# A change to a kernel

A Trainium2 kernel in raw Bass. Each change is traced through the code before it is run; then its result is given, and at the end why.

## The inputs

From the reference program:

~~~python
kernel_name = 'mk_metaformer_d1_conv_nhwc128_2e5e94'
_drawn_inputs = setup_inputs
def setup_inputs(seed: int = 0):
    np.random.seed(seed)
    _w = jnp.asarray
    def _rec_inputs():
        import jax
        import jax.numpy as jnp
        _gk = jax.random.key(seed)
        x = -0.000125 + 0.9999 * jax.random.normal(jax.random.fold_in(_gk, 1), (16, 128, 128, 128), jnp.float32)
        return x
    x = _rec_inputs()
    def _L0_conv_setup():
        import jax, jax.numpy as jnp
        import numpy as np
        DIM = 128
        WS = 4
        NUM_HEADS = 4
        key = jax.random.key(seed)
        k1, k2, k3, k4 = jax.random.split(key, 4)
        x = jax.random.normal(k1, (16, 128, 128, DIM), dtype=jnp.float32)
        w_qkv = jax.random.normal(k2, (DIM, 3 * DIM), dtype=jnp.float32) * (1.0 / np.sqrt(DIM))
        w_proj = jax.random.normal(k3, (DIM, DIM), dtype=jnp.float32) * (1.0 / np.sqrt(DIM))
        b_proj = jax.random.normal(k4, (DIM,), dtype=jnp.float32) * 0.01
        return {'x': x, 'w_qkv': w_qkv, 'w_proj': w_proj, 'b_proj': b_proj}
    _L0_conv_all = _L0_conv_setup()
    _L0_conv_in = {k: v for k, v in _L0_conv_all.items() if k in ('w_qkv', 'w_proj', 'b_proj', )}
    del _L0_conv_all
    def _L0_ffn_setup():
        import jax, jax.numpy as jnp
        import numpy as np
        B, S, D, E, H, O, K = (512, 2048, 128, 64, 512, 128, 8)
        key = jax.random.key(seed)
        k0, k1, k2, k3 = jax.random.split(key, 4)
        x = jax.random.normal(k0, (B, S, D), dtype=jnp.float32)
        gate_w = jax.random.normal(k1, (E, D), dtype=jnp.float32) * (1.0 / np.sqrt(D))
        gate_b = jnp.zeros((E,), dtype=jnp.float32)
        weight1 = jax.random.uniform(k2, (E, D + 1, H), dtype=jnp.float32, minval=-1.0, maxval=1.0) * (1.0 / np.sqrt(D + 1))
        weight2 = jax.random.uniform(k3, (E, H + 1, O), dtype=jnp.float32, minval=-1.0, maxval=1.0) * (1.0 / np.sqrt(H + 1))
        return {'x': x, 'gate_w': gate_w, 'gate_b': gate_b, 'weight1': weight1, 'weight2': weight2}
    _L0_ffn_all = _L0_ffn_setup()
    _L0_ffn_in = {k: v for k, v in _L0_ffn_all.items() if k in ('gate_w', 'gate_b', 'weight1', 'weight2', )}
    del _L0_ffn_all
    return {
        "x": x,
        "L0_conv_w_qkv": _L0_conv_in["w_qkv"],
        "L0_conv_w_proj": _L0_conv_in["w_proj"],
        "L0_conv_b_proj": _L0_conv_in["b_proj"],
        "L0_ffn_gate_w": _L0_ffn_in["gate_w"],
        "L0_ffn_gate_b": _L0_ffn_in["gate_b"],
        "L0_ffn_weight1": _L0_ffn_in["weight1"],
        "L0_ffn_weight2": _L0_ffn_in["weight2"],
    }
def setup_inputs(seed=0):
    import zlib
    import numpy as np
    out = dict(_drawn_inputs(seed))
    spreads = {'L0_ffn_gate_b': (0.0, 0.1)}
    factors = {'L0_conv_b_proj': 5.889,
     'L0_ffn_gate_w': 8.0,
     'L0_ffn_weight1': 8.0,
     'L0_ffn_weight2': 8.0}
    for name, (base, spread) in spreads.items():
        noise = np.random.default_rng([zlib.crc32(name.encode()), seed]).standard_normal(out[name].shape)
        drawn = base * np.exp(spread * noise) if base else spread * noise
        out[name] = jnp.asarray(drawn.astype(out[name].dtype))
    for name, factor in factors.items():
        out[name] = (out[name] * factor).astype(out[name].dtype)
    return out
~~~

## The kernel

This version passes the check below. Parts that the changes do not touch are left out, as marked.

~~~python
from contextlib import ExitStack
import concourse.bass as bass
from concourse import mybir
F32 = mybir.dt.float32
BF16 = mybir.dt.bfloat16
U32 = mybir.dt.uint32
ALU = mybir.AluOpType
ACT = mybir.ActivationFunctionType
X = mybir.AxisListType.X
P = 128
MASKED = -1e30
XT, QKV, SC, SM, PT, PV, ADD, LN2, GATE = 1, 2, 3, 4, 5, 6, 7, 8, 9
def metaformer_layer(nc, x, w_qkv, w_proj, b_proj, gate_w, gate_b, weight1, weight2, out):
    B, HH, WW, C = x.shape
    E, _, HID = weight1.shape
    HEADS = 4
    HD = C // HEADS
    J = 4
    BT = P * J
    S = HH * WW
    NBLK = B * S // BT
    CH = 8
    NCH = NBLK // CH
    QCH = NCH // B
    G = BT // 32
    K8 = 8
    PAIRS = B // 2
    NE = E // 8
    RING = 16
    SCALE = float(HD) ** -0.5
    assert C == P and E == 64 and HID == 4 * P and BT == 4 * WW and NBLK == CH * NCH
    x_blk = x.rearrange("b h w c -> (b h w) c").rearrange("(n p j) c -> n p (j c)", p=P, j=J)
    out_rows = out.rearrange("b h w c -> (b h w) c")
    out_blk = out_rows.rearrange("(n p j) c -> n p (j c)", p=P, j=J)
    expert_dram = nc.dram_tensor("expert_rows", (B, E, C), F32, kind="Internal").ap()
    ctx = ExitStack()
    with ctx:
        def sb(name, shape, dt=F32):
            return ctx.enter_context(nc.sbuf_tensor(name, shape, dt))
        def sem(name):
            return ctx.enter_context(nc.semaphore(name))
        arena_a = sb("arena_a", [P, 8192])
        arena_b = sb("arena_b", [P, 8192])
        arena_c = sb("arena_c", [P, 4096])
        arena_d = sb("arena_d", [P, 2048])
        xin = [arena_d[:, 512 * i:512 * i + 512] for i in range(4)]
# ... lines 47 to 52 left out
        kT = [arena_b[:, 7168 + 512 * i:7680 + 512 * i] for i in range(2)]
        v = [arena_c[:, 512 * i:512 * i + 512] for i in range(4)]
        pr = [arena_c[:, 2048 + 512 * i:2560 + 512 * i] for i in range(2)]
        pT = [arena_c[:, 3072 + 512 * i:3584 + 512 * i] for i in range(2)]
        gathered = arena_a[:, :].rearrange("p (n c) -> p n c", c=C)
        wsel = arena_b[:, :].rearrange("p (b n) -> p b n", b=PAIRS)
        onehot = arena_c[:, :].rearrange("p (n m) -> p n m", m=64)
        oT = [sb(f"oT{i}", [P, 512]) for i in range(2)]
        tn = [sb(f"tn{i}", [P, 512]) for i in range(2)]
        tnT = [sb(f"tnT{i}", [P, 512]) for i in range(2)]
        logits = sb("logits", [P, CH * 256])
        early = sb("early", [P, 1024])
# ... lines 65 to 69 left out
        gb2 = sb("gb2", [P, 1])
        ident = sb("ident", [P, P])
        mask_q = sb("mask_q", [P, P], BF16)
        mask_k = sb("mask_k", [P, 512], BF16)
# ... lines 74 to 93 left out
        sums = sb("sums", [P, NCH])
        b1_in = sb("b1_in", [E, HID])
        b1T = sb("b1T", [P, J, E])
        b2_sb = sb("b2_sb", [P, C])
        w1r = sb("w1r", [P, RING, HID])
        w2r = sb("w2r", [P, RING, HID])
        bank = [ctx.enter_context(nc.psum_tensor(f"bank{i}", [P, 512], F32)) for i in range(8)]
        ps_x, ps_q, ps_k, ps_v, ps_s, ps_o, ps_y, ps_t = bank
# ... lines 102 to 154 left out
        chunk_summed = sem("chunk_summed")
        w1_loaded = [sem(f"w1_loaded{i}") for i in range(RING)]
        w2_loaded = [sem(f"w2_loaded{i}") for i in range(RING)]
        biases_loaded = sem("biases_loaded")
        def slots(eng, step):
            for n in range(2 * CH):
                step(n, n % CH, lambda k, n=n: 0 <= n - k < NBLK, None)
            with eng.Fori(0, NCH - 2) as c:
                for u in range(CH):
                    step(CH * c + (2 * CH + u), u, lambda k: True, c)
            for n in range(NBLK, NBLK + CH + 6):
                step(n, n % CH, lambda k, n=n: 0 <= n - k < NBLK, n // CH - 2)
        def wait_uses(eng, s, n, u, k, ring, per, more=0):
            b = n - k
            if isinstance(b, int):
                if b // ring + 1 + more > 0:
                    eng.wait_ge(s[b % ring], per * (b // ring + 1 + more))
            else:
                off = 2 * CH + u - k
                c8 = n - (2 * CH + u)
                eng.wait_ge(s[off % ring], c8 * (per // ring) + per * (off // ring + 1 + more))
        def after(eng, s, value):
            if not isinstance(value, int) or value > 0:
                eng.wait_ge(s, value)
        def grouped(ap):
            return ap.rearrange("p (a g w) -> p a g w", a=16, w=2)
        def windows(ap):
            return ap.rearrange("p (g a w) -> p a g w", a=16, w=2)
        main = nc.Block()
        with main as block:
            @block.sync
            def _(sp):
# ... lines 187 to 194 left out
                for b in range(2):
                    sp.dma_start(xin[b], x_blk[b]).then_inc(x_loaded[b], 16)
                sp.dma_start(b1_in[:, :], weight1[:, C, :]).then_inc(biases_loaded, 16)
                for h in range(2):
                    sp.dma_start(b2_sb[64 * h:64 * h + 64, :], weight2[:, HID, :]).then_inc(biases_loaded, 16)
                sp.wait_ge(zeroed, 5)
                def step(n, u, has, chunk):
# ... lines 202 to 226 left out
                with sp.Fori(0, NCH - 3) as c:
                    for u in range(CH):
                        step(CH * c + (2 * CH + u), u, lambda k: True, None)
                for n in range(NBLK - CH, NBLK + CH):
                    step(n, n % CH, lambda k, n=n: 0 <= n - k < NBLK, None)
                    e = n - (NBLK - CH)
                    sp.dma_start(w1r[:, e, :], weight1[e, 0:C, :]).then_inc(w1_loaded[e], 16)
                    sp.dma_start(w2r[:, e, :], weight2[e, 0:HID, :].rearrange("(p a) o -> p (a o)", a=J))\
                      .then_inc(w2_loaded[e], 16)
                for i in range(8):
                    sp.wait_ge(stored[i], 16 * (NBLK // 8))
            @block.gpsimd
            def _(pool):
                pool.memset(ident[:, :], 0.0).then_inc(ident_zero, 1)
                pool.memset(arena_a[:, 4096:8192], 0.0).then_inc(zeroed, 1)
                pool.memset(arena_b[:, 0:4096], 0.0).then_inc(zeroed, 1)
# ... lines 243 to 245 left out
                pool.wait_ge(ident_zero, 1)
                pool.affine_select(out=ident[:, :], in_=ident[:, :], compare_op=ALU.not_equal, fill=1.0,
                                   base=0, pattern=[[-1, P]], channel_multiplier=1).then_inc(consts_set, 1)
                pool.wait_ge(consts_set, 4)
# ... lines 250 to 293 left out
            def _(pe):
                pe.wait_ge(consts_set, 4)
                pe.wait_ge(consts_loaded, 96)
                pe.transpose(ps_t[:, 0:E], gw_in[:, :], ident[0:E, 0:E]).then_inc(gw_turned, 1)
                pe.wait_ge(gwT_ready, 1)
                pe.wait_ge(biases_loaded, 48)
                for a in range(J):
                    ins = pe.transpose(ps_x[:, E * a:E * a + E], b1_in[:, a::J], ident[0:E, 0:E])
                ins.then_inc(gw_turned, 1)
                pe.wait_ge(gwT_ready, 2)
                pe.wait_ge(zeroed, 5)
                def step(n, u, has, chunk):
                    if has(QKV):
                        i = (u - QKV) % 2
                        pe.wait_ge(xnT_ready, n - QKV + 1)
                        after(pe, kT_ready, n - QKV)
                        pe.matmul(ps_k[:, :], w_sb[:, C:2 * C], xnT[i][:, :], start=True, stop=True)\
                          .then_inc(k_done, 1)
                    if has(XT):
                        pe.wait_ge(xn_ready, n - XT + 1)
                        after(pe, xnT_ready, n - XT)
                        for j in range(J):
                            ins = pe.transpose(ps_x[:, P * j:P * j + P], xn[(u - XT) % 2][:, P * j:P * j + P],
                                               ident[:, :])
                        ins.then_inc(x_turned, 1)
                    if has(QKV):
                        i = (u - QKV) % 2
                        after(pe, qT_ready, n - QKV)
                        pe.matmul(ps_q[:, :], w_sb[:, 0:C], xnT[i][:, :], start=True, stop=True)\
                          .then_inc(q_done, 1)
                    if has(GATE):
                        pe.wait_ge(tn_ready, n - GATE + 1)
                        after(pe, l_ready, n - GATE)
                        for j in range(J):
                            ins = pe.transpose(ps_t[:, P * j:P * j + P], tn[(u - GATE) % 2][:, P * j:P * j + P],
                                               ident[:, :])
                        ins.then_inc(t_turned, 1)
                    if has(PV):
# ... lines 332 to 336 left out
                        for t in range(J):
                            for h in range(HEADS):
                                m = P * t + HD * h
                                ins = pe.matmul(ps_o[HD * h:HD * h + HD, P * t:P * t + P], vv[:, m:m + HD],
                                                pb[:, :, m:m + 32], start=True, stop=True)
                        ins.then_inc(pv_done, 1)
                    if has(QKV):
                        i = (u - QKV) % 2
                        after(pe, v_ready, n - QKV)
                        for t in range(J):
                            ins = pe.matmul(ps_v[:, P * t:P * t + P], xnT[i][:, P * t:P * t + P],
                                            w_sb[:, 2 * C:3 * C], start=True, stop=True)
                        ins.then_inc(v_done, 1)
                    if has(SC):
# ... lines 351 to 353 left out
                        after(pe, shifted, n - SC)
                        pe.matmul(ps_s[:, :], mask_q[:, :], mask_k[:, :], start=True, stop=False,
                                  skip_group_check=True)
                        kk = kbd[i].rearrange("p (h m) -> p h m", h=HEADS)
                        for t in range(J):
                            for g in range(4):
                                m = 32 * (4 * t + g)
                                ins = pe.matmul(ps_s[32 * g:32 * g + 32, P * t:P * t + P], qT[i][:, m:m + 32],
                                                kk[:, :, m:m + 32], start=False, stop=(t == 3),
                                                skip_group_check=True)
                        ins.then_inc(scored, 1)
                    if has(PV):
                        pe.wait_ge(oT_ready, n - PV + 1)
                        after(pe, t_ready, n - PV)
                        for j in range(J):
                            ins = pe.matmul(ps_y[:, P * j:P * j + P], oT[(u - PV) % 2][:, P * j:P * j + P],
                                            wp_sb[:, :], start=True, stop=True)
                        ins.then_inc(y_done, 1)
                    if has(GATE):
                        pe.wait_ge(tnT_ready, n - GATE + 1)
                        for hf in range(2):
                            ins = pe.matmul(ps_t[64 * hf:64 * hf + 64, 0:256], gwT[:, :],
                                            tnT[(u - GATE) % 2][:, 256 * hf:256 * hf + 256], start=True, stop=True)
                        ins.then_inc(gate_done, 1)
                slots(pe, step)
            @block.scalar
            def _(act):
                act.wait_ge(consts_set, 4)
                nc.scalar.activation(early[:, 0:1], ident[:, 0:1], ACT.Exp).then_inc(exp_primed, 1)
                act.wait_ge(exp_primed, 1)
                act.sem_inc(chunk_summed, 1)
                act.wait_ge(gw_turned, 1)
                nc.scalar.activation(gwT[:, :], ps_t[:, 0:E], ACT.Copy).then_inc(gwT_ready, 1)
                act.wait_ge(gw_turned, 2)
                nc.scalar.activation(b1T[:, :, :], ps_x[:, 0:J * E].rearrange("p (a e) -> p a e", a=J), ACT.Copy)\
                    .then_inc(gwT_ready, 1)
                act.wait_ge(gwT_ready, 2)
                def step(n, u, has, chunk):
# ... lines 392 to 401 left out
                    if has(QKV):
                        i = (u - QKV) % 2
                        act.wait_ge(k_done, n - QKV + 1)
                        if has(QKV + 2):
                            wait_uses(act, kbd_moved, n, u, QKV + 2, 2, 64)
                        nc.scalar.activation(kT[i], ps_k[:, :], ACT.Copy).then_inc(kT_ready, 1)
                    if has(XT):
                        act.wait_ge(x_turned, n - XT + 1)
                        if has(XT + 2):
                            act.wait_ge(v_done, n - XT - 2 + 1)
                        nc.scalar.activation(windows(xnT[(u - XT) % 2]), grouped(ps_x[:, :]), ACT.Copy)\
                            .then_inc(xnT_ready, 1)
                    if has(SM):
# ... lines 415 to 417 left out
                    if has(QKV):
                        i = (u - QKV) % 2
                        act.wait_ge(q_done, n - QKV + 1)
                        if has(QKV + 2):
                            act.wait_ge(scored, n - QKV - 2 + 1)
                        nc.scalar.activation(qT[i], ps_q[:, :], ACT.Copy).then_inc(qT_ready, 1)
                    if has(GATE):
                        act.wait_ge(t_turned, n - GATE + 1)
                        if has(GATE + 2):
                            act.wait_ge(gate_done, n - GATE - 2 + 1)
                        nc.scalar.activation(
                            tnT[(u - GATE) % 2][:, :].rearrange("c (f p a) -> c a f p", f=2, a=2),
                            ps_t[:, :].rearrange("c (a f p) -> c a f p", a=2, f=2), ACT.Copy).then_inc(tnT_ready, 1)
                    if has(PV):
                        act.wait_ge(pv_done, n - PV + 1)
                        if has(PV + 2):
                            act.wait_ge(y_done, n - PV - 2 + 1)
                        nc.scalar.activation(grouped(oT[(u - PV) % 2][:, :]), windows(ps_o[:, :]), ACT.Copy)\
                            .then_inc(oT_ready, 1)
                    if has(QKV):
                        act.wait_ge(v_done, n - QKV + 1)
                        if has(QKV + 4):
                            act.wait_ge(pv_done, n - QKV - 4 + 1)
                        nc.scalar.activation(v[(u - QKV) % 4], ps_v[:, :], ACT.Copy).then_inc(v_ready, 1)
                    if has(0):
                        i = u % 2
# ... lines 444 to 451 left out
                    if u == 7 and has(GATE + 6):
                        act.wait_ge(l_ready, n - GATE - 3 + 1)
                        if chunk is not None:
                            act.wait_ge(chunk_summed, chunk + 2)
                        nc.scalar.activation(logits[:, 0:1024], early[:, :], ACT.Copy).then_inc(early_copied, 1)
                    if u == 5 and chunk is not None:
                        act.wait_ge(negm_ready, chunk + 1)
# ... lines 459 to 554 left out
                            dve.wait_ge(tn_ready, n - LN2 - 2 + 1)
                        dve.scalar_tensor_tensor(out=nmr[i][:, lo:hi], in0=mean2[i][:, lo:hi], scalar=-0.5,
                                                 in1=rstd[i][:, lo:hi], op0=ALU.mult, op1=ALU.mult)\
                           .then_inc(nmr_ready, 1)
                    if u == 1 and chunk is not None:
                        dve.max(v8[:, :], logits[:, :]).then_inc(v8_ready, 1)
                    if u == 4 and chunk is not None:
                        dve.wait_ge(v8_ready, chunk + 1)
                        dve.wait_ge(chunk_summed, chunk + 1)
                        dve.tensor_scalar(negm[:, :], v8[:, 0:1], -1.0, None, ALU.mult).then_inc(negm_ready, 1)
                        dve.max_index(i8[:, :], v8[:, :], logits[:, :]).then_inc(i8_ready, 1)
                        dve.tensor_copy(vals[:, bass.ds(8 * chunk, 8)], v8[:, :])
                        dve.wait_ge(i8_ready, chunk + 1)
                        dve.tensor_scalar(toks[:, bass.ds(8 * chunk, 8)], i8[:, :], 2.0, half[:, 0:1],
                                          ALU.mult, ALU.add).then_inc(chunk_kept, 1)
                slots(dve, step)
        cand_v, cand_t = (arena_d[:, 512 * i:512 * i + 512].rearrange("p (b f m) -> p b f m", b=PAIRS, f=2)
                          for i in range(2))
        cand_s = sb("cand_s", [P, PAIRS, 2, 4])
        chunk_base = arena_b[:, 0:NCH * K8].rearrange("p (c k) -> p c k", k=K8)
        iota64 = sb("iota64", [P, 64])
        earlier = arena_d[:, 1024:2048]
        top_m = sb("top_m", [P, PAIRS])
        rel_m = sb("rel_m", [P, PAIRS, 8])
        den = sb("den", [P, PAIRS])
        rden = sb("rden", [P, PAIRS])
        top_v = sb("top_v", [P, PAIRS, K8])
        top_i = sb("top_i", [P, PAIRS, K8], U32)
        top_f = sb("top_f", [P, 64])
        top_p = sb("top_p", [P, 64])
        tokf = sb("tokf", [P, 64])
        toku = sb("toku", [P, 64], U32)
        twice = sb("twice", [P, 64])
        put_f = sb("put_f", [P, 64])
        put_u = sb("put_u", [P, 64], U32)
        g_raw = sb("g_raw", [P, 64, 6])
        g_mv = sb("g_mv", [P, 64, 2])
        g_var = sb("g_var", [P, 64])
        g_rstd = sb("g_rstd", [P, 64])
        g_coef = sb("g_coef", [P, 64])
        g_mean = sb("g_mean", [P, 64])
        g_off = sb("g_off", [P, PAIRS])
        TOKENS_AT = {1: (3,), 3: (4,), 5: (5,), 7: (6,)}
        STATS = (0, 1, 2), (3, 4, 5), (6, 7)
        pooled = tn[0], tn[1]
        pooledT = arena_c[:, 1024:2048].rearrange("p (b r e) -> p b r e", r=2, e=E)
        hid = oT
        tok_rows = logits[:, 0:1024], logits[:, 1024:2048]
        hits = early
        outs = [arena_c[:, 2048 + 512 * i:2560 + 512 * i].rearrange("p (a o) -> p a o", a=J) for i in range(2)]
        expert_out = arena_c[:, 0:1024].rearrange("p (b c) -> p b c", c=C)
        spare = sb("spare", [P, 1])
        tail_consts = sem("tail_consts")
        based = sem("based")
        cands_moved = sem("cands_moved")
        d_step = sem("d_step")
        m_shift = sem("m_shift")
        m_exp = sem("m_exp")
        v_shift = sem("v_shift")
        v_exp = sem("v_exp")
        toku_ready = sem("toku_ready")
        gathers_in = [sem(f"gathers_in{b}") for b in range(PAIRS)]
        h_copied = sem("h_copied")
        g_var_ready = sem("g_var_ready")
        g_rstd_ready = sem("g_rstd_ready")
        pooled_ready = sem("pooled_ready")
        pooled_turned = sem("pooled_turned")
        pooledT_ready = sem("pooledT_ready")
        h_done = sem("h_done")
        h_biased = sem("h_biased")
        h_ready = sem("h_ready")
        o_done = sem("o_done")
        o_copied = sem("o_copied")
        o_stored = [sem(f"o_stored{i}") for i in range(2)]
        eo_loaded = sem("eo_loaded")
        eo_ready = sem("eo_ready")
        tokr_done = sem("tokr_done")
        tokr_copied = sem("tokr_copied")
        tokr_used = sem("tokr_used")
        wsel_ready = sem("wsel_ready")
        put_ready = sem("put_ready")
        rows_done = sem("rows_done")
        rows_added = sem("rows_added")
        rows_put = sem("rows_put")
        ps_h, ps_e, ps_r, ps_w = bank[0:2], bank[2:4], bank[4:6], bank[6:8]
        cv64 = cand_v[:, :, :, :].rearrange("p b f m -> p b (f m)")
        ct64 = cand_t[:, :, :, :].rearrange("p b f m -> p b (f m)")
        cs8 = cand_s[:, :, :, :].rearrange("p b f q -> p b (f q)")
        cm8 = cand_v[:, :, :, :].rearrange("p b f (q k) -> p b (f q) k", k=K8)[:, :, :, 0]
        with nc.Block() as block:
            @block.sync
            def _(sp):
                sp.wait_ge(based, 1)
                for par in range(2):
                    for hf in range(2):
                        d, s = slice(64 * par, 64 * par + 64), slice(64 * hf, 64 * hf + 64)
                        sp.dma_start(cand_v[d, :, hf, :],
                                     vals[s, :].rearrange("p (b r m) -> p b r m", r=2, m=4 * K8)[:, :, par, :])\
                          .then_inc(cands_moved, 16)
                        sp.dma_start(cand_t[d, :, hf, :],
                                     toks[s, :].rearrange("p (b r m) -> p b r m", r=2, m=4 * K8)[:, :, par, :])\
                          .then_inc(cands_moved, 16)
                        sp.dma_start(cand_s[d, :, hf, :],
                                     sums[s, :].rearrange("p (b r m) -> p b r m", r=2, m=4)[:, :, par, :])\
                          .then_inc(cands_moved, 16)
                for e in range(RING, E):
                    sp.wait_ge(o_done, (e - RING) // 8 + 1)
                    sp.dma_start(w1r[:, e % RING, :], weight1[e, 0:C, :]).then_inc(w1_loaded[e % RING], 16)
                    sp.dma_start(w2r[:, e % RING, :], weight2[e, 0:HID, :].rearrange("(p a) o -> p (a o)", a=J))\
                      .then_inc(w2_loaded[e % RING], 16)
                for i in range(2):
                    sp.wait_ge(o_stored[i], 128)
                for par in range(2):
                    sp.dma_start(expert_out[64 * par:64 * par + 64, :, :],
                                 expert_dram.rearrange("(b r) e o -> r e b o", r=2)[par])\
                      .then_inc(eo_loaded, 16)
            @block.gpsimd
            def _(pool):
                pool.iota(chunk_base[:, :, :], pattern=[[2 * 256 * CH, NCH], [0, K8]], base=0, channel_multiplier=0,
                          allow_small_or_imprecise_dtypes=True).then_inc(tail_consts, 1)
                pool.iota(iota64[:, :], pattern=[[1, 64]], base=0, channel_multiplier=0,
                          allow_small_or_imprecise_dtypes=True).then_inc(tail_consts, 1)
                pool.memset(earlier[:, :], 1.0).then_inc(tail_consts, 1)
                pool.wait_ge(tail_consts, 3)
                last = earlier[:, (K8 - 1) * P:]
                pool.affine_select(out=last, in_=last, compare_op=ALU.is_gt, fill=0.0, base=0,
                                   pattern=[[-1, P]], channel_multiplier=1).then_inc(tail_consts, 1)
                def gather(b):
                    pool.wait_ge(toku_ready, b + 1)
                    for n in range(K8 * b, K8 * b + K8):
                        pool.indirect_dma_start(gathered[:, n, :], None, out_rows,
                                                bass.IndirectOffsetOnAxis(ap=toku[:, n:n + 1], axis=0))\
                            .then_inc(gathers_in[b], 16)
                def rstd_of(i):
                    n = slice(K8 * STATS[i][0], K8 * STATS[i][-1] + K8)
                    pool.wait_ge(g_var_ready, i + 1)
                    pool.tensor_tensor(g_rstd[:, n], g_var[:, n], minus_half[:, n], ALU.pow)\
                        .then_inc(g_rstd_ready, 1)
                for b in range(PAIRS):
                    gather(b)
                    if b == 4:
                        rstd_of(0)
                rstd_of(1)
                rstd_of(2)
                for g in range(NE):
                    pool.wait_ge(h_copied, g + 1)
                    hv = hid[g % 2][:, :].rearrange("p (e a b) -> p e a b", e=8, a=J)
                    pool.tensor_tensor(hv, hv, b1T[:, :, 8 * g:8 * g + 8].rearrange("p a e -> p e a").unsqueeze(3)
                                       .to_broadcast([P, 8, J, B]), ALU.add).then_inc(h_biased, 1)
                for b in range(PAIRS):
                    for q in range(2):
                        pool.wait_ge(rows_added, 2 * b + q + 1)
                        if q == 0:
                            pool.wait_ge(put_ready, b + 1)
                        for k in range(4):
                            n = K8 * b + 4 * q + k
                            pool.indirect_dma_start(out_rows, bass.IndirectOffsetOnAxis(ap=put_u[:, n:n + 1], axis=0),
                                                    gathered[:, n, :], None, bounds_check=B * S - 1,
                                                    oob_is_err=False).then_inc(rows_put, 16)
                pool.wait_ge(rows_put, 64 * 16)
            @block.vector
            def _(dve):
                count = [0]
                def keep(ins):
                    count[0] += 1
                    ins.then_inc(d_step, 1)
                def kept():
                    dve.wait_ge(d_step, count[0])
                dve.wait_ge(tail_consts, 4)
                t3 = toks[:, :].rearrange("p (c k) -> p c k", k=K8)
                dve.tensor_tensor(t3, t3, chunk_base[:, :, :], ALU.add).then_inc(based, 1)
                dve.wait_ge(cands_moved, 12 * 16)
                keep(dve.tensor_reduce(top_m[:, :], cv64, X, ALU.max))
                kept()
                dve.tensor_tensor(rel_m[:, :, :], cm8, top_m[:, :].unsqueeze(2).to_broadcast([P, PAIRS, 8]),
                                  ALU.subtract).then_inc(m_shift, 1)
                for b in range(PAIRS):
                    ins = dve.max(top_v[:, b, :], cv64[:, b, :])
                keep(ins)
                kept()
                for b in range(PAIRS):
                    ins = dve.max_index(top_i[:, b, :], top_v[:, b, :], cv64[:, b, :])
                keep(ins)
                kept()
                keep(dve.tensor_copy(top_f[:, :], top_i[:, :, :].rearrange("p b k -> p (b k)")))
                kept()
                for b in range(PAIRS):
                    o = onehot[:, K8 * b:K8 * b + K8, :]
# ... lines 743 to 807 left out
                def select(b):
                    rows = tok_rows[b % 2]
                    dve.wait_ge(tokr_copied, b + 1)
                    for k in range(K8):
                        n = K8 * b + k
                        dst = wsel[:, b, :] if k == 0 else hits[:, :]
                        keep(dve.tensor_scalar(dst, rows, tokf[:, n:n + 1], top_p[:, n:n + 1],
                                               ALU.is_equal, ALU.mult))
                        if k:
                            kept()
                            keep(dve.tensor_tensor(wsel[:, b, :], wsel[:, b, :], hits[:, :], ALU.add))
                            kept()
# ... lines 820 to 835 left out
                def add_rows(b):
                    for q in range(2):
                        n = K8 * b + 4 * q
                        dve.wait_ge(rows_done, 2 * b + q + 1)
                        rows = gathered[:, n:n + 4, :].rearrange("p n c -> p (n c)")
                        dve.tensor_tensor(rows, ps_r[q][:, :], rows, ALU.add).then_inc(rows_added, 1)
                select(0)
                stats(0)
                find_first(0)
                pool_rows(0)
                select(1)
                stats(1)
                stats(2)
                pool_rows(1)
                pool_rows(2)
                find_first(1)
                for b in range(2, PAIRS - 2):
                    select(b)
                    find_first(b)
                select(PAIRS - 2)
                dve.wait_ge(eo_loaded, 32)
                dve.tensor_tensor(expert_out[:, :, :], expert_out[:, :, :],
                                  b2_sb[:, :].unsqueeze(1).to_broadcast([P, PAIRS, C]), ALU.add)\
                   .then_inc(eo_ready, 1)
                add_rows(0)
                find_first(PAIRS - 2)
                add_rows(1)
                add_rows(2)
                select(PAIRS - 1)
                add_rows(3)
                add_rows(4)
                find_first(PAIRS - 1)
                for b in range(5, PAIRS):
                    add_rows(b)
            @block.scalar
            def _(act):
                act.wait_ge(m_shift, 1)
                nc.scalar.activation(rel_m[:, :, :], rel_m[:, :, :], ACT.Exp).then_inc(m_exp, 1)
                act.wait_ge(v_shift, 1)
                nc.scalar.activation(top_p[:, :], top_p[:, :], ACT.Exp).then_inc(v_exp, 1)
                def rows_of_tokens(b):
                    if b >= 2:
                        act.wait_ge(tokr_used, b - 1)
                    for q in range(2):
                        act.wait_ge(tokr_done, 2 * b + q + 1)
                        ins = nc.scalar.activation(tok_rows[b % 2][:, 512 * q:512 * q + 512], ps_w[q][:, :], ACT.Copy)
                    ins.then_inc(tokr_copied, 1)
                for b in range(3):
                    rows_of_tokens(b)
                for q in range(2):
                    act.wait_ge(pooled_turned, q + 1)
                    nc.scalar.activation(pooledT[:, 4 * q:4 * q + 4, :, :].rearrange("p b r e -> p (b r e)"),
                                         ps_e[q][:, :], ACT.Copy).then_inc(pooledT_ready, 1)
                for g in range(NE):
                    act.wait_ge(h_done, g + 1)
                    if g >= 2:
                        act.wait_ge(o_done, g - 1)
                    nc.scalar.activation(hid[g % 2][:, :], ps_h[g % 2][:, :], ACT.Copy).then_inc(h_copied, 1)
                    for b in TOKENS_AT.get(g, ()):
                        rows_of_tokens(b)
                    act.wait_ge(h_biased, g + 1)
                    nc.scalar.activation(hid[g % 2][:, :], hid[g % 2][:, :], ACT.Gelu).then_inc(h_ready, 1)
                    if g % 2:
                        big = g // 2
                        act.wait_ge(o_done, g + 1)
                        if big >= 2:
                            act.wait_ge(o_stored[big % 2], 64)
                        for q in range(4):
                            nc.scalar.activation(outs[big % 2][32 * q:32 * q + B, :, :].rearrange("p a o -> p (a o)"),
                                                 ps_e[big % 2][32 * q:32 * q + B, :], ACT.Copy).then_inc(o_copied, 1)
                        act.wait_ge(o_copied, 4 * (big + 1))
                        for q in range(4):
                            act.dma_start(expert_dram[:, 16 * big + q:16 * big + 16:4, :],
                                          outs[big % 2][32 * q:32 * q + B, :, :]).then_inc(o_stored[big % 2], 16)
                rows_of_tokens(PAIRS - 1)
            @block.tensor
            def _(pe):
                pe.wait_ge(toku_ready, PAIRS)
                def rows_of_tokens(b):
                    for q in range(2):
                        if b:
                            pe.wait_ge(tokr_copied, b)
                        for k in range(4):
                            n = K8 * b + 4 * q + k
                            ins = pe.matmul(ps_w[q][:, P * k:P * k + P], tokf[:, n:n + 1].to_broadcast([P, P]),
                                            ident[:, :], start=True, stop=True)
                        ins.then_inc(tokr_done, 1)
                def hidden(g):
                    if g >= 2:
                        pe.wait_ge(h_copied, g - 1)
                    for m in range(8):
                        e = 8 * g + m
                        pe.wait_ge(w1_loaded[e % RING], 16 * (e // RING + 1))
                        for a in range(J):
                            ins = pe.matmul(ps_h[g % 2][:, (J * m + a) * B:(J * m + a + 1) * B],
                                            w1r[:, e % RING, a::J],
                                            pooledT[:, :, :, e], start=True, stop=True)
                    ins.then_inc(h_done, 1)
                def expert_rows(g):
                    pe.wait_ge(h_ready, g + 1)
                    big = g // 2
                    if g % 2 == 0 and big >= 2:
                        pe.wait_ge(o_copied, 4 * (big - 1))
                    for m in range(8):
                        e = 8 * g + m
                        pe.wait_ge(w2_loaded[e % RING], 16 * (e // RING + 1))
                        q, col = e % 4, (e % 16) // 4
                        for a in range(J):
                            ins = pe.matmul(ps_e[big % 2][32 * q:32 * q + B, C * col:C * col + C],
                                            hid[g % 2][:, (J * m + a) * B:(J * m + a + 1) * B],
                                            w2r[:, e % RING, C * a:C * a + C], start=(a == 0), stop=(a == J - 1))
                    ins.then_inc(o_done, 1)
                for b in range(3):
                    rows_of_tokens(b)
                for q in range(2):
                    pe.wait_ge(pooled_ready, 2 + q)
                    for b in range(4):
                        ins = pe.transpose(ps_e[q][:, P * b:P * b + P], pooled[q][:, C * b:C * b + C], ident[:, :])
                    ins.then_inc(pooled_turned, 1)
                pe.wait_ge(pooledT_ready, 2)
                hidden(0)
                for g in range(NE):
                    for b in TOKENS_AT.get(g, ()):
                        rows_of_tokens(b)
                    if g + 1 < NE:
                        hidden(g + 1)
                    expert_rows(g)
                rows_of_tokens(PAIRS - 1)
                pe.wait_ge(eo_ready, 1)
                for b in range(PAIRS):
                    pe.wait_ge(put_ready, b + 1)
                    for q in range(2):
                        if b:
                            pe.wait_ge(rows_added, 2 * (b - 1) + q + 1)
                        for k in range(4):
                            ins = pe.matmul(ps_r[q][:, C * k:C * k + C],
                                            wsel[:, b, P * (4 * q + k):P * (4 * q + k) + P],
                                            expert_out[:, b, :], start=True, stop=True)
                        ins.then_inc(rows_done, 1)
_INS = ["x", "L0_conv_w_qkv", "L0_conv_w_proj", "L0_conv_b_proj", "L0_ffn_gate_w", "L0_ffn_gate_b",
        "L0_ffn_weight1", "L0_ffn_weight2"]
def kernel(**inputs):
    import numpy as _np
    import concourse.bacc as _bacc
    from concourse.bass_utils import run_bass_kernel_spmd as _run
    nc = _bacc.Bacc("TRN2", target_bir_lowering=False, num_devices=1)
    arrays, args = {}, []
    for name in _INS:
        a = _np.ascontiguousarray(inputs[name])
        arrays[f"in_{name}"] = a
        args.append(nc.dram_tensor(f"in_{name}", a.shape, mybir.dt.from_np(a.dtype), kind="ExternalInput").ap())
    args.append(nc.dram_tensor("out_0", inputs["x"].shape, F32, kind="ExternalOutput").ap())
    metaformer_layer(nc, *args)
    r = _run(nc, [arrays], core_ids=[0])
    return r.results[0]["out_0"]
~~~

## The check

Each version is built for the chip and then run in the instruction-level simulator with its race detector on. The run must end, and the outputs must be finite and agree with the reference within bounds. A version can fail by a data race, a semaphore race, a deadlock, NaN or inf, wrong values, a read of memory that it has not written, or a refusal by the build. The simulator fills memory that was never written with NaN and refuses most reads of bytes that still belong to an earlier tile. The race detector takes semaphore waits and drains, with what follows from them, as order. Queue order serves between TensorE's matmuls and transposes, except in the row-tile case below; on another engine it does not order a compute instruction's write after an earlier compute instruction's read, whatever the distance. It also counts as data races, when nothing orders them, two engines on one PSUM bank and 32-partition quadrant, reads included; two matmuls from different row tiles of one tiling mode into one bank and quadrant; and two Pool instructions in which different Q7 cores both read or both write the same 16 partitions, the cores being counted from each operand's start partition. A wait on an engine's compute instruction covers its earlier compute instructions. Most reads of SBUF or PSUM bytes last written under another tensor's name are refused, padding included.

## Change 1, to the kernel above

~~~diff
--- before.py
+++ after.py
@@ -594,14 +594,15 @@
         g_coef = sb("g_coef", [P, 64])
         g_mean = sb("g_mean", [P, 64])
         g_off = sb("g_off", [P, PAIRS])
-        TOKENS_AT = {1: (3,), 3: (4,), 5: (5,), 7: (6,)}
+        TOKENS_AT = {0: (3,), 3: (4,), 5: (5,), 7: (6,)}
         STATS = (0, 1, 2), (3, 4, 5), (6, 7)
         pooled = tn[0], tn[1]
-        pooledT = arena_c[:, 1024:2048].rearrange("p (b r e) -> p b r e", r=2, e=E)
+        pooledT = arena_c[:, 1024:1040 + B * E]
         hid = oT
+        h_rows = tnT
         tok_rows = logits[:, 0:1024], logits[:, 1024:2048]
         hits = early
-        outs = [arena_c[:, 2048 + 512 * i:2560 + 512 * i].rearrange("p (a o) -> p a o", a=J) for i in range(2)]
+        outs = [arena_c[:, 3072 + 512 * i:3584 + 512 * i].rearrange("p (a o) -> p a o", a=J) for i in range(2)]
         expert_out = arena_c[:, 0:1024].rearrange("p (b c) -> p b c", c=C)
         spare = sb("spare", [P, 1])
         tail_consts = sem("tail_consts")
@@ -615,6 +616,8 @@
         toku_ready = sem("toku_ready")
         gathers_in = [sem(f"gathers_in{b}") for b in range(PAIRS)]
         h_copied = sem("h_copied")
+        h_turned = sem("h_turned")
+        h_placed = sem("h_placed")
         g_var_ready = sem("g_var_ready")
         g_rstd_ready = sem("g_rstd_ready")
         pooled_ready = sem("pooled_ready")
@@ -657,11 +660,15 @@
                         sp.dma_start(cand_s[d, :, hf, :],
                                      sums[s, :].rearrange("p (b r m) -> p b r m", r=2, m=4)[:, :, par, :])\
                           .then_inc(cands_moved, 16)
-                for e in range(RING, E):
-                    sp.wait_ge(o_done, (e - RING) // 8 + 1)
-                    sp.dma_start(w1r[:, e % RING, :], weight1[e, 0:C, :]).then_inc(w1_loaded[e % RING], 16)
-                    sp.dma_start(w2r[:, e % RING, :], weight2[e, 0:HID, :].rearrange("(p a) o -> p (a o)", a=J))\
-                      .then_inc(w2_loaded[e % RING], 16)
+                for g in range(RING // 8, NE):
+                    for e in range(8 * g, 8 * g + 8):
+                        if e % 4 == 0:
+                            sp.wait_ge(h_done, (e - RING) // 4 + 1)
+                        sp.dma_start(w1r[:, e % RING, :], weight1[e, 0:C, :]).then_inc(w1_loaded[e % RING], 16)
+                    sp.wait_ge(o_done, g - RING // 8 + 1)
+                    for e in range(8 * g, 8 * g + 8):
+                        sp.dma_start(w2r[:, e % RING, :], weight2[e, 0:HID, :].rearrange("(p a) o -> p (a o)", a=J))\
+                          .then_inc(w2_loaded[e % RING], 16)
                 for i in range(2):
                     sp.wait_ge(o_stored[i], 128)
                 for par in range(2):
@@ -697,7 +704,7 @@
                 rstd_of(1)
                 rstd_of(2)
                 for g in range(NE):
-                    pool.wait_ge(h_copied, g + 1)
+                    pool.wait_ge(h_placed, 2 * g + 2)
                     hv = hid[g % 2][:, :].rearrange("p (e a b) -> p e a b", e=8, a=J)
                     pool.tensor_tensor(hv, hv, b1T[:, :, 8 * g:8 * g + 8].rearrange("p a e -> p e a").unsqueeze(3)
                                        .to_broadcast([P, 8, J, B]), ALU.add).then_inc(h_biased, 1)
@@ -884,13 +891,24 @@
                     rows_of_tokens(b)
                 for q in range(2):
                     act.wait_ge(pooled_turned, q + 1)
-                    nc.scalar.activation(pooledT[:, 4 * q:4 * q + 4, :, :].rearrange("p b r e -> p (b r e)"),
-                                         ps_e[q][:, :], ACT.Copy).then_inc(pooledT_ready, 1)
+                    nc.scalar.activation(
+                        pooledT[:, 0:B * E].rearrange("p (e m) -> p e m", m=B)[:, :, 8 * q:8 * q + 8],
+                        ps_e[q][:, :].rearrange("p (m e) -> p e m", e=E), ACT.Copy).then_inc(pooledT_ready, 1)
+                nc.scalar.activation(pooledT[:, B * E:], ident[:, 0:B], ACT.Copy).then_inc(pooledT_ready, 1)
                 for g in range(NE):
-                    act.wait_ge(h_done, g + 1)
-                    if g >= 2:
-                        act.wait_ge(o_done, g - 1)
-                    nc.scalar.activation(hid[g % 2][:, :], ps_h[g % 2][:, :], ACT.Copy).then_inc(h_copied, 1)
+                    for h in range(2):
+                        act.wait_ge(h_done, 2 * g + h + 1)
+                        if g:
+                            act.wait_ge(h_turned, 2 * (g - 1) + h + 1)
+                        nc.scalar.activation(h_rows[h][:, :], ps_h[h][:, :], ACT.Copy).then_inc(h_copied, 1)
+                    for h in range(2):
+                        act.wait_ge(h_turned, 2 * g + h + 1)
+                        if g >= 2:
+                            act.wait_ge(o_done, g - 1)
+                        nc.scalar.activation(
+                            hid[g % 2][:, 256 * h:256 * h + 256].rearrange("p (q a b) -> p q a b", q=4, a=J),
+                            ps_r[h][:, :].rearrange("p (a q d b) -> p q a d b", a=J, q=4, d=2)[:, :, :, 0, :],
+                            ACT.Copy).then_inc(h_placed, 1)
                     for b in TOKENS_AT.get(g, ()):
                         rows_of_tokens(b)
                     act.wait_ge(h_biased, g + 1)
@@ -921,16 +939,23 @@
                                             ident[:, :], start=True, stop=True)
                         ins.then_inc(tokr_done, 1)
                 def hidden(g):
-                    if g >= 2:
-                        pe.wait_ge(h_copied, g - 1)
-                    for m in range(8):
-                        e = 8 * g + m
-                        pe.wait_ge(w1_loaded[e % RING], 16 * (e // RING + 1))
+                    for h in range(2):
+                        if g:
+                            pe.wait_ge(h_copied, 2 * (g - 1) + h + 1)
+                        for q in range(4):
+                            e = 8 * g + 4 * h + q
+                            pe.wait_ge(w1_loaded[e % RING], 16 * (e // RING + 1))
+                            ins = pe.matmul(ps_h[h][32 * q:32 * q + 32, :],
+                                            pooledT[:, B * e:B * e + 32], w1r[:, e % RING, :], start=True, stop=True)
+                        ins.then_inc(h_done, 1)
+                def turn_hidden(g):
+                    for h in range(2):
+                        pe.wait_ge(h_copied, 2 * g + h + 1)
+                        if g:
+                            pe.wait_ge(h_placed, 2 * (g - 1) + h + 1)
                         for a in range(J):
-                            ins = pe.matmul(ps_h[g % 2][:, (J * m + a) * B:(J * m + a + 1) * B],
-                                            w1r[:, e % RING, a::J],
-                                            pooledT[:, :, :, e], start=True, stop=True)
-                    ins.then_inc(h_done, 1)
+                            ins = pe.transpose(ps_r[h][:, P * a:P * a + P], h_rows[h][:, a::J], ident[:, :])
+                        ins.then_inc(h_turned, 1)
                 def expert_rows(g):
                     pe.wait_ge(h_ready, g + 1)
                     big = g // 2
@@ -952,14 +977,17 @@
                     for b in range(4):
                         ins = pe.transpose(ps_e[q][:, P * b:P * b + P], pooled[q][:, C * b:C * b + C], ident[:, :])
                     ins.then_inc(pooled_turned, 1)
-                pe.wait_ge(pooledT_ready, 2)
+                pe.wait_ge(pooledT_ready, 3)
                 hidden(0)
+                turn_hidden(0)
                 for g in range(NE):
                     for b in TOKENS_AT.get(g, ()):
                         rows_of_tokens(b)
                     if g + 1 < NE:
                         hidden(g + 1)
                     expert_rows(g)
+                    if g + 1 < NE:
+                        turn_hidden(g + 1)
                 rows_of_tokens(PAIRS - 1)
                 pe.wait_ge(eo_ready, 1)
                 for b in range(PAIRS):
~~~

### Trace

**Step 1. The diff, hunk by hunk.**
- Token batch 3 moves from g=1 to g=0. `pooledT` becomes flat columns 1024..2063 of `arena_c`. `h_rows = tnT` is new. `outs` moves to columns 3072..4095.
- `h_turned` and `h_placed` are new semaphores.
- SP splits the reloads: w1 waits on `h_done` every four experts, w2 on `o_done` every eight.
- Pool waits on `h_placed` instead of `h_copied`.
- ACT lays `pooledT` out as (e, m), adds 16 filler columns, copies `ps_h` to `h_rows`, then `ps_r` to `hid`.
- PE makes [32, 512] products per expert in `ps_h`, and `turn_hidden` transposes them into `ps_r` (banks 4 and 5).
- PE waits for `pooledT_ready` 3 and runs `turn_hidden` after `expert_rows`.

**Step 2. Shape and layout of pooledT.**
B*E = 16*64 = 1024, so the slice 1024:2064 holds 1040 columns. `ps_e[q]` holds four 128-column transposes, which the old code read as (b r e); its 8 values of (b r) are m, with e=64. The new input view "p (m e) -> p e m" is [P, 64, 8], and the output slice `[:, :, 8*q:8*q+8]` of [P, 64, 16] is also [P, 64, 8]. Expert e therefore owns columns 16e..16e+15, in batch order 0..15.

The matmul reads `pooledT[:, B*e:B*e+32]`. For e=0 that is 0..31; for e=63 it is 1008..1039, ending exactly at the filler. Is any of it unwritten? The two copies cover 0..1023 and `pooledT[:, B*E:]` takes `ident[:, 0:B]`. PE's `pe.wait_ge(pooledT_ready, 3)` covers all three, and the ident bytes were finished in the main block.

**Step 3. Other users of arena_c.**
`expert_out` is 0..1023, `pooledT` 1024..2063, and `outs` 3072..4095, so these three do not overlap. The `onehot` view spans the whole arena; the printed part uses it on DVE before `select(0)`. ACT's first `pooledT` write follows `pooled_turned`, which follows PE's wait on `pooled_ready`, which DVE raises later in its own stream; a wait on that instruction covers DVE's earlier ones. `outs` is written later still. `find_first`, `stats` and `pool_rows` are partly left out, so scratch use inside them cannot be settled here; the printed aliases give them none in 3072..4095.

**Step 4. The new hidden product.**
For g=0, h=0, q=0..3, e=0..3: `lhsT` is [128, 32], `rhs` `w1r[:, e, :]` is [128, 512], and the output is `ps_h[0][32q:32q+32, :]`, one full 2 KiB bank width. The four outputs are in different quadrants. Does start=True in one clear another? The Trainium skill's PSUM page puts the zero region at the bank times the written quadrants, so they are independent. They are column tiles with K=128, not different row tiles, so the bank rule for row tiles is not met. All 128 partitions get written; rows 16..31 of each quadrant hold the next expert's batch, or filler, and are finite.

**Step 5. The turn and the placement.**
`h_rows[h][:, a::J]` is [128, 128], and its transpose puts hidden unit 4p+a on partition p, as the old `w1r[:, e, a::J]` did. Columns of `ps_r[h]` are (a, q, d, b) = 4*4*2*16 = 512. Taking d=0 discards the junk rows. The output is 256h + 64q + 16a + b; `expert_rows` reads (J*m+a)*B with m=4h+q, which is 256h + 64q + 16a. The indices agree, and the bias view (e a b) is unchanged. Both access patterns have three free dimensions, and the PSUM read on ACT is legal.

**Step 6. Reuse of each buffer.**
- `ps_h[h]`: `hidden(1)` waits `h_copied` 1, then 2; `hidden(7)` waits 13, then 14. Each is the copy of the previous trip and same h.
- `h_rows[h]`: ACT at g=1 waits `h_turned` 1 and 2, so the transposes have read it. `tnT`'s known previous readers are in the main block.
- `ps_r[h]`: `turn_hidden(1)` waits `h_placed` 1 and 2; trip 7 waits 13 and 14.
- `hid[g%2]`: placement at g=2 waits `o_done` 1, so `expert_rows(0)` has finished; at g=7 it waits 6, for `expert_rows(5)`.
- Pool at g waits `h_placed` 2g+2: both halves, 2 for g=0 and 16 for g=7.

Is the final row product safe on `ps_r` with no wait at b=0? PE has passed `h_ready` 8 in `expert_rows(7)`. That follows `h_biased` 8, which follows `h_placed` 16, so ACT's reads are over.

**Step 7. SP reloads.**
The removed wait was `o_done` before w1. Expert 16 now waits `h_done` 1, after experts 0..3 were read; 20 waits 2; 24 waits 3; 60 waits 12, covering experts 44..47. Each matches its slot's last reader. For w2, g=2 waits `o_done` 1 and g=7 waits 6, again the old reader of the slots. A second load on one `w1_loaded` semaphore follows PE's wait for the first, so no two are in flight together.

**Step 8. Can the streams lock?**
PE: hidden(0) → `h_done` 2. ACT copies → `h_copied` 2. PE turn(0) → `h_turned` 2; ACT places. Then both sides do tokens 3: PE needs `tokr_copied` 3, already done; ACT needs `tokr_used` 2. If that comes from `find_first(1)`, whose lines are left out, it precedes `select(2)` and needs no token batch beyond 1. PE then does hidden(1), and expert_rows(0) on `h_ready` 1. ACT at g=1 copies `h_done` 3 and 4 before needing `h_turned` 3, which PE gives after expert_rows(0).

At g=1 ACT waits `o_done` 2. PE meanwhile runs hidden(2), needing w1 16..23, which depend only on `h_done` 1 and 2. In the middle, hidden(4) needs SP past `o_done` 2, and PE has by then done expert_rows(2), so `o_done` is 3. At the end g=7 has no next hidden or turn, and `h_turned` stops at 16 as ACT expects. No cycle appears.

**Step 9. Weighing.**
The riskiest new access is PE's transpose into `ps_r` while ACT empties the same banks; `pe.wait_ge(h_placed, 2 * (g - 1) + h + 1)` closes it. The next is the w1 overwrite, closed by `sp.wait_ge(h_done, (e - RING) // 4 + 1)`. What remains is unseen use of the moved `outs` columns or `tnT`. No printed line produces a failure, so the forecast is that the version passes.

Verdict before the run: it passes the check (chance of passing: 88 in 100).

### Result

The version passed the check.

## Why change 1 passed

A near version deadlocked:

~~~text
DeadlockException: Deadlock detected!
simulate(): machine quiescent with 27 timeline(s) still parked — deadlock:
  core 0 I-4975: parked on SemWait { wait: SyncWait { sync_type: semaphore, id: 227, ant_name: Some("o_done"), wait_mode: sem_ge_imm, wait_value: Some(2), wait_reg: None }, receive_overhead_ns: 0 }
  core 0 I-5281: parked on SemWait { wait: SyncWait { sync_type: semaphore, id: 218, ant_name: Some("h_placed"), wait_mode: sem_ge_imm, wait_value: Some(6), wait_reg: None }, receive_overhead_ns: 35 }
[cut]
~~~

From that version to this one:

~~~diff
--- before.py
+++ after.py
@@ -949,4 +949,5 @@
                                             pooledT[:, B * e:B * e + 32], w1r[:, e % RING, :], start=True, stop=True)
                         ins.then_inc(h_done, 1)
+                def turn_hidden(g):
                     for h in range(2):
                         pe.wait_ge(h_copied, 2 * g + h + 1)
@@ -979,4 +980,5 @@
                 pe.wait_ge(pooledT_ready, 3)
                 hidden(0)
+                turn_hidden(0)
                 for g in range(NE):
                     for b in TOKENS_AT.get(g, ()):
@@ -985,4 +987,6 @@
                         hidden(g + 1)
                     expert_rows(g)
+                    if g + 1 < NE:
+                        turn_hidden(g + 1)
                 rows_of_tokens(PAIRS - 1)
                 pe.wait_ge(eo_ready, 1)
~~~

PE runs `hidden(g + 1)` before `expert_rows(g)`, so at an odd g nothing in `hidden(g + 1)` may need ACT's copy of trip g + 1. In this version `hidden(2)` needs from ACT only `h_copied` 3 and 4, which ACT gives at g=1. `expert_rows(1)` then raises `o_done` to 2. Only afterwards does `turn_hidden(2)` wait `h_copied` 5 and 6. The line `turn_hidden(g + 1)`, placed after `expert_rows(g)`, keeps this right.

In the near version the line `def turn_hidden(g):` is absent, so the transposes stand inside `hidden`. At g=1 PE therefore waits in `hidden(2)` for `h_copied` 5. ACT gives that only at g=2, but at odd g=1 it first stops at `act.wait_ge(o_done, g + 1)`, that is 2. PE would raise that in `expert_rows(1)`, which comes after `hidden(2)`.

The message shows two of the parked waits. One is on `o_done` 2, a value for which ACT waits at its g=1 and SP at its g=3, by `sp.wait_ge(o_done, g - RING // 8 + 1)`; the message does not name the engine. The other is on `h_placed` 6, which is Pool's `2 * g + 2` at g=2. PE's own park is in the cut part, so its place is worked out from the code. The deciding rule comes from the code: each engine's in-order stream of waits.

The trace in hindsight. The forecast was right. Step 8 decided it: it runs `hidden(2)` while ACT waits `o_done` 2, and puts the turn after the expert rows. It does not recite the `h_copied` 3 and 4 that `hidden(2)` needs; step 6 gives that pattern.

Step 8's "depend only on `h_done` 1 and 2" is false: SP's loads of experts 16 to 23 also stand behind `sp.wait_ge(based, 1)`, which is met long before. Its conclusion stands.

Step 8 guessed where `tokr_used` is raised. Step 3's scratch use and step 6's earlier `tnT` readers rested on left-out lines. The pass shows that none of these fails in the simulator; a chip was not run. Step 9 named the `ps_r` reuse as riskiest, while the near run broke on PE's order.

To carry over. When a stage is added to a software-pipelined loop in which one engine runs the next trip's first stage before this trip's last, check that the early part waits for no increment that the partner gives only after this trip's last stage. Trace the odd trip, where ACT also waits `o_done` for its own g.
